# A change to a kernel

A Trainium2 kernel in Tile. Each change is traced through the code before it is run; then its result is given, and at the end why.

## The inputs

From the reference program:

~~~python
kernel_name = 'mk_prb_d2_jaxref_r8_9703f1'
~~~

The reference program's inputs, by name, type and shape:

~~~text
L0_attn_x: float32 [4, 256, 512]
L0_attn_Wq_d: float32 [512, 12]
L0_attn_bq_d: float32 [12]
L0_attn_W_qk: float32 [12, 128]
L0_attn_b_qk: float32 [128]
L0_attn_Wkv_d: float32 [512, 4]
L0_attn_bkv_d: float32 [4]
L0_attn_Wv_u: float32 [4, 512]
L0_attn_bv_u: float32 [512]
L0_attn_Wo: float32 [512, 512]
L0_attn_bo: float32 [512]
L0_ffn_W_gate: float16 [1792, 512]
L0_ffn_W_up: float16 [1792, 512]
L0_ffn_W_down: float16 [512, 1792]
L1_attn_in_proj_w: float32 [512, 2048]
L1_attn_conv_w: float32 [1024, 4]
L1_attn_conv_b: float32 [1024]
L1_attn_x_proj_w: float32 [64, 1024]
L1_attn_dt_proj_w: float32 [1024, 32]
L1_attn_dt_bias: float32 [1024]
L1_attn_A_log: float32 [1024, 16]
L1_attn_D_param: float32 [1024]
L1_attn_out_proj_w: float32 [512, 1024]
L1_attn_dt_ln_w: float32 [32]
L1_attn_B_ln_w: float32 [16]
L1_attn_C_ln_w: float32 [16]
L1_ffn_base_W: float32 [512, 512]
L1_ffn_router_W: float32 [8, 512]
L1_ffn_lora_A: float32 [8, 512, 16]
L1_ffn_lora_B: float32 [8, 16, 512]
~~~

## The kernel

This version passes the check below.

~~~python
from contextlib import ExitStack
import concourse.bass as bass
import concourse.tile as tile
from concourse import mybir
from concourse._compat import with_exitstack
F16 = mybir.dt.float16
F32 = mybir.dt.float32
F32R = mybir.dt.float32r
AF = mybir.ActivationFunctionType
ALU = mybir.AluOpType
AX = mybir.AxisListType
PSUM = bass.MemoryType.PSUM
DRAM = bass.MemoryType.DRAM
P = 128
B, S, D = 4, 256, 512
T = B * S
NTB = T // P
HC = D // P
NH, KVL, QL = 32, 4, 12
M = 1792
MC = M // P
DIN, NST, KC, RK = 1024, 16, 4, 32
DC = DIN // P
NE, LR = 8, 16
NG = 4
NB = P // NG
LN_EPS = 1e-5
RMS_EPS = 1e-6
C_ID, C_REP, C_MK, C_MQ, C_REV, C_BLK, C_END = 0, 128, 256, 260, 264, 280, 344
V_CW, V_CB, V_DB, V_AL, V_D, V_END = 0, 4, 5, 6, 22, 23
@with_exitstack
def block_kernel(
    ctx: ExitStack,
    tc: tile.TileContext,
    x_d: bass.AP,
    cst_d: bass.AP,
    wlat_d: bass.AP,
    wqk_d: bass.AP,
    blat_d: bass.AP,
    wvt_d: bass.AP,
    wo_d: bass.AP,
    bo_d: bass.AP,
    wgu_d: bass.AP,
    wd_d: bass.AP,
    inx_d: bass.AP,
    inz_d: bass.AP,
    vec_d: bass.AP,
    xp_d: bass.AP,
    dtw_d: bass.AP,
    lnw_d: bass.AP,
    ow_d: bass.AP,
    base_d: bass.AP,
    rl_d: bass.AP,
    lb_d: bass.AP,
    out_d: bass.AP,
):
    nc = tc.nc
    mm = nc.tensor.matmul
    ctx.enter_context(tc.manual_schedule())
    keep = ctx.enter_context(tc.tile_pool(name="keep", bufs=1))
    x = keep.tile([P, NTB, D], F32, name="x")
    cst = keep.tile([P, C_END], F32, name="cst")
    def load_block(tb, eng):
        eng.dma_start(x[:, tb, :], x_d[tb * P : (tb + 1) * P, :])
    load_block(0, nc.scalar)
    nc.sync.dma_start(cst, cst_d)
    load_block(1, nc.scalar)
    load_block(2, nc.sync)
    load_block(3, nc.sync)
    ident = cst[:, C_ID : C_ID + P]
    rep = cst[:, C_REP : C_REP + P]
    eps = keep.tile([P, 3], F32, name="eps")
    nc.vector.memset(eps[:, 0:1], LN_EPS)
    nc.vector.memset(eps[:, 1:2], RMS_EPS)
    nc.vector.memset(eps[:, 2:3], -1.0)
    l0 = ctx.enter_context(ExitStack())
    psmm = ctx.enter_context(tc.tile_pool(name="psmm", bufs=3, space=PSUM))
    ps0 = ExitStack()
    pssc = ps0.enter_context(tc.tile_pool(name="pssc", bufs=2, space=PSUM))
    psav = ps0.enter_context(tc.tile_pool(name="psav", bufs=1, space=PSUM))
    att = ExitStack()
    ap1 = att.enter_context(tc.tile_pool(name="att", bufs=1, side="right"))
    wlat = ap1.tile([P, HC, QL + P], F32, name="wlat")
    nc.sync.dma_start(wlat, wlat_d)
    wqk = ap1.tile([QL, 1 + 2 * P], F32, name="wqk")
    nc.sync.dma_start(wqk, wqk_d)
    blat = ap1.tile([P, 3], F32, name="blat")
    nc.sync.dma_start(blat, blat_d)
    mat = l0.enter_context(tc.tile_pool(name="mat", bufs=1))
    m_att = mat.tile([P, 2, D], F32, name="m_att")
    live = {}
    fold = ExitStack()
    make = fold.enter_context(tc.tile_pool(name="fold", bufs=1))
    bo = mat.tile([1, D + P], F32, name="bo")
    idh = ident.rearrange("p (g h r) -> p g h r", g=4, h=4)
    zq = make.tile([P, 4, 4 + P], F32, name="zq")
    nc.gpsimd.memset(zq, 0.0)
    zs = make.tile([40, 4, P], F32, name="zs")
    nc.gpsimd.memset(zs, 0.0)
    zz = make.tile([40, S], F32, name="zz")
    nc.gpsimd.memset(zz, 0.0)
    selq = ap1.tile([P, 4, 4 + P], F32R, name="selq")
    selk = ap1.tile([40, 4, P], F32R, name="selk")
    ks = ap1.tile([40, S], F32R, name="ks")
    mask = ap1.tile([P, 8], F32, name="mask")
    zk = ap1.tile([P, NTB, 56], F32, name="zk")
    nc.gpsimd.memset(zk, 0.0)
    mpl2 = []
    for i in range(2):
        t = ap1.tile([P, 2, 4, 32], F32, name=f"mpl{i}")
        nc.gpsimd.memset(t, 0.0)
        mpl2.append(t)
    def selections():
        zh = zq[:, :, 4:].rearrange("p g (h r) -> p g h r", h=4)
        for r in (0, 8):
            nc.gpsimd.tensor_copy(zh[:, :, :, r : r + 4], idh[:, :, :, 0:4])
        nc.gpsimd.tensor_copy(selq, zq)
        for h4 in range(4):
            for k in range(2):
                nc.gpsimd.tensor_copy(
                    zs[32 * k : 32 * k + 8, h4, 32 * h4 + 8 * k : 32 * h4 + 8 * k + 8].rearrange(
                        "p (a r) -> p a r", a=2
                    ),
                    ident[32 * k : 32 * k + 8, 32 * k : 32 * k + 4].unsqueeze(1)
                    .to_broadcast([8, 2, 4]),
                )
            nc.gpsimd.tensor_copy(
                zs[0:8, h4, 32 * h4 + 16 : 32 * h4 + 24], ident[0:8, 4:5].to_broadcast([8, 8])
            )
        nc.gpsimd.tensor_copy(selk, zs)
        nc.gpsimd.tensor_copy(ks, zz)
    def masks():
        nc.vector.tensor_reduce(
            mask, ident.rearrange("p (h r) -> p r h", h=4)[:, 16:24, :], AX.X, ALU.add
        )
        nc.vector.tensor_scalar_mul(mask, mask, -1.0)
    def fold_load():
        live["wvt"] = ffn.tile([P, 4, P], F32, tag="g", name="wvt", bufs=2)
        nc.sync.dma_start(live["wvt"], wvt_d)
        live["wo"] = ap1.tile([P, 4, D], F32, tag="pe", name="wo", bufs=2)
        nc.sync.dma_start(live["wo"], wo_d)
        nc.sync.dma_start(bo, bo_d)
    def fold_att(hf):
        wvt, wo = live["wvt"], live["wo"]
        pm = psmm.tile([P, D], F32, tag="mm", name="pm")
        for c in range(2):
            mm(pm, lhsT=wvt[:, 2 * hf + c, :], rhs=wo[:, 2 * hf + c, :],
               start=(c == 0), stop=(c == 1 and hf == 1))
        if hf == 0:
            mm(pm, lhsT=bo[:, D : D + P], rhs=bo[:, 0:D], start=False, stop=True)
        nc.scalar.copy(m_att[:, hf, :], pm)
    tok = {}
    def ln_begin(th):
        tok[th] = (
            ap1.tile([P, HC, 512], F32, tag="pe", name="xnT", bufs=2),
            tuple(ffn.tile([P, HC, 512], F32R, tag=f"x{n}", name=f"x{n}") for n in ("hi", "lo")),
            ap1.tile([P, 4, 2], F32, tag="ln_mv", name="mv"),
            ap1.tile([P, 4], F32, tag="ln_rs", name="rs"),
        )
    def ln_stats(th, i):
        mv = tok[th][2]
        st = ap1.tile([P, 6], F32, tag="ln_st", name="st", bufs=2)
        nc.vector.bn_stats(st, x[:, 4 * th + i, :])
        nc.vector.bn_aggr(mv[:, i, :], st)
    def ln_root(th, i, n):
        mv, rs = tok[th][2:]
        nc.scalar.activation(rs[:, i : i + n], mv[:, i : i + n, 1], AF.Sqrt, bias=eps[:, 0:1])
    def ln_scale(th, i, n):
        mv, rs = tok[th][2:]
        nc.vector.reciprocal(rs[:, i : i + n], rs[:, i : i + n])
        for k in range(i, i + n):
            xn = ap1.tile([P, D], F32, tag="ln_xn", name="xn", bufs=2)
            nc.vector.tensor_scalar(
                xn, x[:, 4 * th + k, :], mv[:, k, 0:1], rs[:, k : k + 1], ALU.subtract, ALU.mult
            )
            tok[th, k] = xn
    def ln_turn(th, i):
        xnT, (hi, lo) = tok[th][:2]
        pt = psmm.tile([P, HC, P], F32, tag="mm", name="pt")
        for hc in range(HC):
            nc.tensor.transpose(pt[:, hc, :], tok[th, i][:, hc * P : (hc + 1) * P], ident)
        w = slice(i * P, (i + 1) * P)
        nc.scalar.copy(hi[:, :, w], pt)
        nc.scalar.copy(xnT[:, :, w], pt)
        tok[th, i] = pt
    def ln_rest(th, i):
        hi, lo = tok[th][1]
        w = slice(i * P, (i + 1) * P)
        nc.vector.tensor_tensor(lo[:, :, w], tok[th, i], hi[:, :, w].bitcast(F32), ALU.subtract)
    qs, kms = {}, {}
    def latents(b):
        xnT = tok[b // 2][0][:, :, b % 2 * S : (b % 2 + 1) * S]
        pl = psmm.tile([P, 2, S], F32, tag="mm", name="pl")
        for hc in range(HC):
            mm(pl[:8, 0, :], lhsT=wlat[:, hc, QL : QL + 8], rhs=xnT[:, hc, :],
               start=(hc == 0), stop=(hc == HC - 1))
        kT = ap1.tile([8, S], F32, tag="kT", name="kT")
        nc.scalar.activation(kT, pl[:8, 0, :], AF.Identity, bias=blat[0:8, 2:3])
        nc.scalar.copy(ks[0:8, :], kT)
        nc.vector.tensor_tensor(ks[32:40, :], kT, ks[0:8, :].bitcast(F32), ALU.subtract)
        yield
        pc = psmm.tile([P, 2, S], F32, tag="mm", name="pc")
        for hc in range(HC):
            mm(pc[:QL, 0, :], lhsT=wlat[:, hc, 0:QL], rhs=xnT[:, hc, :],
               start=(hc == 0), stop=(hc == HC - 1))
        cq = ap1.tile([P, 512], F32, tag="rd", name="cq")[:QL, 0:S]
        nc.scalar.activation(cq, pc[:QL, 0, :], AF.Identity, bias=wqk[:, 0:1])
        yield
        km = ap1.tile([P, 4, S], F32R, tag="km", name="km", bufs=2)
        for h in range(2):
            p = psmm.tile([P, 2, S], F32, tag="mm", name="pkm")
            for i in range(2):
                mm(p[:, i, :], lhsT=selk[:, 2 * h + i, :], rhs=ks, start=True, stop=True)
            (nc.scalar.copy if h else nc.vector.tensor_copy)(km[:, 2 * h : 2 * h + 2, :], p)
        kms[b] = km
        yield
        pq = psmm.tile([P, 2, S], F32, tag="mm", name="pq")
        q8 = ap1.tile([P, 2, S], F32, tag="q8", name="q8")
        for hf in range(2):
            mm(pq[:, hf, :], lhsT=wqk[:, 1 + hf * P : 1 + (hf + 1) * P], rhs=cq,
               start=True, stop=True)
        for hf in range(2):
            nc.vector.tensor_scalar(
                q8[:, hf, :], pq[:, hf, :], blat[:, hf : hf + 1], 1.0 / KVL**0.5,
                ALU.add, ALU.mult,
            )
        part = [ap1.tile([P, 2, S], F32R, tag=f"q{n}", name=f"q{n}") for n in ("hi", "lo")]
        nc.scalar.copy(part[0], q8)
        nc.vector.tensor_tensor(part[1], q8, part[0].bitcast(F32), ALU.subtract)
        yield
        pz = psmm.tile([P, 2, 8], F32, tag="mm", name="pz")
        for i in range(2):
            nc.tensor.transpose(pz[:, i, :], kT[:, i * P : (i + 1) * P], ident[0:8, 0:8])
        nc.vector.tensor_copy(zk[:, 2 * b : 2 * b + 2, 24:32], pz)
        yield
        qg = ap1.tile([P, 4, 2, S], F32R, tag="qg", name="qg", bufs=2)
        qs[b] = qg
        for gq in range(4):
            p = psmm.tile([P, 2, S], F32, tag="mm", name="pqg")
            for hf in range(2):
                for k in range(2):
                    mm(p[:, hf, :], lhsT=selq[:, gq, 4 - 4 * k : 4 - 4 * k + P],
                       rhs=part[k][:, hf, :], start=(k == 0), stop=(k == 1))
            (nc.scalar.copy if gq % 2 else nc.vector.tensor_copy)(qg[:, gq], p)
            yield
    def scores_max(b, j):
        gq, hf, qb = j // 4, j // 2 % 2, j % 2
        sc = pssc.tile([P, 2, 512], F32, tag="sc", name="sc")
        for hp in range(2):
            mm(sc[:, hp, :], lhsT=qs[b][:, gq, hf, qb * P : (qb + 1) * P],
               rhs=kms[b][:, 2 * hp : 2 * hp + 2, :], start=True, stop=True)
        nc.vector.tensor_reduce(
            mpl2[b % 2][:, qb, :, 16 + 2 * gq + hf].rearrange("p (a i) -> p a i", a=2),
            sc.rearrange("p a (i k) -> p a i k", i=2), AX.X, ALU.max,
        )
    def put_max(b):
        pm = psmm.tile([P, S], F32, tag="mm", name="pmT")
        for qb in range(2):
            nc.tensor.transpose(
                pm[:, qb * P : (qb + 1) * P], mpl2[b % 2][:, qb].rearrange("p h r -> p (h r)"),
                ident,
            )
        for gq in range(4):
            for hf in range(2):
                g = 2 * gq + hf
                q = qs[b][:, gq, hf, :]
                nc.vector.scalar_tensor_tensor(
                    q, pm, mask[:, g : g + 1], q.bitcast(F32), ALU.mult, ALU.add
                )
    avs, pes = {}, {}
    def attend(b, k, t):
        c, h4 = k // 4, k % 4
        if t == 0:
            pes[b, k] = ap1.tile([P, 4, 512], F32, tag="pe", name="pe", bufs=2)
        sc = pssc.tile([P, 2, 512], F32, tag="sc", name="scT")
        for j in range(2):
            mm(sc[:, j, :], lhsT=kms[b][:, h4, c * P : (c + 1) * P], rhs=qs[b][:, 2 * t + j],
               start=True, stop=True)
        nc.scalar.activation(pes[b, k][:, 2 * t : 2 * t + 2, :], sc, AF.Exp)
    def weigh(b, k):
        c, h4 = k // 4, k % 4
        if k == 0:
            avs[b] = psav.tile([P, 2, S], F32, tag="av", name="av")
        for gq in range(4):
            mm(avs[b][32 * gq : 32 * gq + 32].rearrange("p a b -> p (a b)"),
               lhsT=zk[:, 2 * b + c, 24 - 8 * h4 : 56 - 8 * h4], rhs=pes[b, k][:, gq, :],
               start=(c == 0 and h4 == 0), stop=(c == 1 and h4 == 3))
    def normalize(b, ff):
        o8 = ap1.tile([P, 2, S], F32, tag="q8", name="o8")
        nc.scalar.copy(o8, avs[b])
        go(ff, 3)
        pd = psmm.tile([P, 2, S], F32, tag="mm", name="pden")
        mm(pd.rearrange("p a b -> p (a b)"), lhsT=rep, rhs=o8.rearrange("p a b -> p (a b)"),
           start=True, stop=True)
        rd = ap1.tile([P, 2, S], F32, tag="rd", name="rd")
        for i in range(2):
            w = slice(i * P, (i + 1) * P)
            nc.vector.reciprocal(rd[:, :, w], pd[:, :, w])
            nc.vector.tensor_tensor(
                o8ns[b // 2][:, :, b % 2 * S + i * P : b % 2 * S + (i + 1) * P],
                o8[:, :, w], rd[:, :, w], ALU.mult,
            )
            if i == 0:
                go(ff, 1)
    o8ns, hids, wgus = {}, {}, {}
    NW = 2 * MC
    def load_w(i):
        if i < 2 * NW:
            t = ffn.tile([P, HC, P], F32R, tag="wgu", name="wgu", bufs=5)
            nc.gpsimd.dma_start(t, wgu_d[i % NW // 2, :, i % 2])
            wgus[i] = t
    def gate_up(th):
        hi, lo = hids[th]
        xs = tok[th][1]
        for m in range(MC):
            for k in range(2):
                i = th * NW + 2 * m + k
                load_w(i + 4)
                if th == 0 and k == 0 and m % 2 == 1:
                    nc.gpsimd.dma_start(wd[:, m - 1 : m + 1, :], wd_d[:, m - 1 : m + 1, :])
                ps = psmm.tile([P, 512], F32, tag="mm", name="pg" if k == 0 else "pu")
                for hc in range(HC):
                    for j in range(2):
                        mm(ps, lhsT=wgus[i][:, hc, :], rhs=xs[j][:, hc, :],
                           start=(hc == 0 and j == 0), stop=(hc == HC - 1 and j == 1))
                    if hc < HC - 1:
                        yield
                if k == 0:
                    g = ffn.tile([P, 512], F32, tag="g", name="g", bufs=2)
                    nc.scalar.activation(g, ps, AF.Silu)
                else:
                    nc.vector.tensor_tensor(g, g, ps, ALU.mult)
                    nc.gpsimd.tensor_copy(hi[:, m, :], g)
                    nc.vector.tensor_tensor(lo[:, m, :], g, hi[:, m, :].bitcast(F32), ALU.subtract)
                yield
    def down(th, i):
        tb = 4 * th + i
        po = psmm.tile([P, D], F32, tag="mm", name="po")
        for hf in range(2):
            mm(po, lhsT=o8ns[th][:, hf, i * P : (i + 1) * P], rhs=m_att[:, hf, :],
               start=(hf == 0), stop=False)
        yield
        for m in range(MC):
            for j in range(2):
                mm(po, lhsT=hids[th][j][:, m, i * P : (i + 1) * P], rhs=wd[:, m, :],
                   start=False, stop=(m == MC - 1 and j == 1))
            if m < MC - 1 or th:
                yield
        nc.vector.tensor_tensor(x[:, tb, :], x[:, tb, :], po, ALU.add)
        yield
    def go(gen, n=1000):
        for _ in range(n):
            if next(gen, 1) == 1:
                break
    def hidden(th):
        o8ns[th] = hid.tile([P, 2, 512], F32, tag="o8n", name="o8n")
        hids[th] = tuple(
            hid.tile([P, MC, 512], F32R, tag=f"h{n}", name=f"h{n}") for n in ("hi", "lo")
        )
    def attention(b, ff, after, first, step, side=()):
        put_max(b)
        go(ff, first)
        side = list(side)
        for k in range(8):
            attend(b, k, 0)
            go(ff, 1)
            attend(b, k, 1)
            go(ff, 1)
            if after:
                scores_max(b + 1, 2 * k)
            if k:
                weigh(b, k - 1)
            if after:
                scores_max(b + 1, 2 * k + 1)
            go(ff, step - 2)
            if side:
                f, *args = side.pop(0)
                f(*args)
        go(ff, 1)
        weigh(b, 7)
        go(ff, 1)
        normalize(b, ff)
    ffn = att.enter_context(tc.tile_pool(name="ffn", bufs=1, side="right"))
    nc.scalar.preload_act_table_set("sqrt_and_others")
    selections()
    fold.close()
    for i in range(4):
        load_w(i)
    ln_begin(0)
    for i in range(2):
        ln_stats(0, i)
        ln_root(0, i, 1)
    for i in range(4):
        ln_scale(0, i, 1)
        ln_turn(0, i)
        if i < 2:
            ln_stats(0, i + 2)
            ln_root(0, i + 2, 1)
        if i:
            ln_rest(0, i - 1)
    ln_rest(0, 3)
    fold_load()
    for tb in range(4, NTB):
        load_block(tb, nc.sync)
    hid = l0.enter_context(tc.tile_pool(name="hid", bufs=1))
    wd = hid.tile([P, MC, D], F32R, name="wd")
    hidden(0)
    ff = gate_up(0)
    masks()
    first, second = latents(0), latents(1)
    for _ in range(9):
        go(first, 1)
        go(ff, 1)
    for j in range(16):
        scores_max(0, j)
        if j in (4, 8):
            fold_att(j // 8)
            go(ff, 1)
        else:
            go(ff, 2 if j % 3 else 1)
        if j % 2 == 1:
            go(second, 1)
    go(second)
    attention(0, ff, True, 8, 4)
    attention(1, ff, False, 8, 2, [(ln_begin, 1)] + [(ln_stats, 1, i) for i in range(4)]
              + [(ln_root, 1, 0, 4), (ln_scale, 1, 0, 2)])
    go(ff)
    ff = (0 for i in range(4) for _ in down(0, i))
    go(ff, 4)
    for i in range(4):
        ln_turn(1, i)
        go(ff, 2)
        if i == 1:
            ln_scale(1, 2, 2)
        ln_rest(1, i)
        go(ff, 1)
    first, second = latents(2), latents(3)
    for _ in range(9):
        go(first, 1)
        go(ff, 1)
    for j in range(16):
        scores_max(2, j)
        go(ff, 2)
        if j % 2 == 1:
            go(second, 1)
    go(second)
    go(ff)
    hidden(1)
    ff = gate_up(1)
    attention(2, ff, True, 10, 4)
    attention(3, ff, False, 10, 4)
    go(ff)
    att.close()
    ps0.close()
    w1 = ctx.enter_context(tc.tile_pool(name="w1", bufs=1, side="right"))
    psx = ctx.enter_context(tc.tile_pool(name="psx", bufs=1, space=PSUM))
    psy = ctx.enter_context(tc.tile_pool(name="psy", bufs=1, space=PSUM))
    psb = ctx.enter_context(tc.tile_pool(name="psb", bufs=1, space=PSUM))
    scr = ctx.enter_context(tc.tile_pool(name="scr", bufs=4, space=DRAM))
    HALF = DC // 2
    NP = DC // 2
    NU = NST // NG
    PER = DC * NU
    xns, xcs, nrms, dts, szs, crows = {}, {}, {}, {}, {}, {}
    def weights(d, c0):
        t = w1.tile([P, 2, HC, P], F32, tag="w_in", name="w_in", bufs=3)
        nc.sync.dma_start(t, d[:, c0 : c0 + 2])
        return t
    w_of = {}
    w_of["x", 0, 0] = weights(inx_d, 0)
    vec = w1.tile([P, DC, V_END], F32, name="vec")
    nc.sync.dma_start(vec, vec_d)
    w_of["x", 0, 1] = weights(inx_d, 2)
    xpw = w1.tile([P, DC, 64], F32, name="xpw")
    nc.sync.dma_start(xpw, xp_d)
    lnw = w1.tile([64, 1], F32, name="lnw")
    nc.sync.dma_start(lnw, lnw_d)
    dtw = w1.tile([RK, DIN], F32, name="dtw")
    nc.sync.dma_start(dtw, dtw_d)
    w_of["x", 0, 2] = weights(inx_d, 4)
    al = w1.tile([P, DC, NG, NST], F32, tag="u", name="al")
    for n in range(NG):
        for k in range(NG):
            nc.sync.dma_start(
                al[n * NB : (n + 1) * NB, :, k, :],
                vec_d[k * NB : (k + 1) * NB, :, V_AL : V_AL + NST],
            )
    aneg = w1.tile([P, DC, NG, NU], F32, name="aneg")
    stack = w1.tile([P, NB], F32, name="stack")
    bcsel = w1.tile([64, 2, NU, P], F32, name="bcsel")
    nc.vector.tensor_copy(
        bcsel.rearrange("p k g (n j) -> p (k g n) j", n=NG),
        ident[0:64, RK : RK + 2 * NST].unsqueeze(2).to_broadcast([64, 2 * NST, NB]),
    )
    nc.vector.tensor_reduce(stack, ident.rearrange("p (n j) -> p j n", n=NG), AX.X, ALU.add)
    dgs = w1.tile([P, DC, P], F32, name="dgs")
    pads = []
    for i in range(2):
        t = w1.tile([P, 2, KC - 1 + S], F32, name=f"pad{i}")
        nc.gpsimd.memset(t[:, :, 0 : KC - 1], 0.0)
        pads.append(t)
    decay = []
    def decay_tile(pool):
        t = pool.tile([P, NG, S], F32, name=f"decay{len(decay)}")
        nc.gpsimd.memset(t[:, :, 0:1], 0.0)
        decay.append(t)
    decay_tile(w1)
    decay_tile(w1)
    ysum = psy.tile([P, S], F32, name="ysum")
    brow = psb.tile([P, NU, S], F32, name="brow")
    def odd(b):
        return act if b % 2 else w1
    def exp_set():
        nc.scalar.preload_act_table_set("natural_log_exp_and_others")
    def norm_stats(b):
        mv = w1.tile([P, 2, 2], F32, tag="mv1", name="mv1", bufs=2)
        for i in range(2):
            st = w1.tile([P, 6], F32, tag="st1", name="st1", bufs=2)
            nc.vector.bn_stats(st, x[:, 2 * b + i, :])
            nc.vector.bn_aggr(mv[:, i, :], st)
        rs = w1.tile([P, 2], F32, tag="rsn", name="rsn", bufs=2)
        nc.scalar.activation(rs, mv[:, :, 1], AF.Sqrt, bias=eps[:, 0:1])
        exp_set()
        live["ln", b] = mv, rs
    def norm_scale(b):
        mv, rs = live["ln", b]
        nc.vector.reciprocal(rs, rs)
        sh = w1.tile([P, 2], F32, tag="sh1", name="sh1", bufs=2)
        nc.vector.scalar_tensor_tensor(sh, mv[:, :, 0], -1.0, rs, ALU.mult, ALU.mult)
        out = []
        for i in range(2):
            t = w1.tile([P, D], F32, tag="xnt", name="xnt", bufs=2)
            nc.scalar.activation(t, x[:, 2 * b + i, :], AF.Identity, bias=sh[:, i : i + 1],
                                 scale=rs[:, i : i + 1])
            out.append(t)
        live["xnt", b] = out
    def norm_turn(b, i):
        pt = psmm.tile([P, HC, P], F32, tag="mm", name="pt")
        for hc in range(HC):
            nc.tensor.transpose(pt[:, hc, :], live["xnt", b][i][:, hc * P : (hc + 1) * P], ident)
        live["pt", b, i] = pt
    def norm_copy(b, i):
        if i == 0:
            xns[b] = odd(b).tile([P, HC, S], F32, tag="xn1T", name="xn1T")
        nc.scalar.copy(xns[b][:, :, i * P : (i + 1) * P], live["pt", b, i])
    def px_mm(b, p, i):
        if i == 0:
            live["px", b, p] = psmm.tile([P, 2, S], F32, tag="mm", name="px")
        w, px = w_of["x", b, p], live["px", b, p]
        for hc in range(HC):
            mm(px[:, i, :], lhsT=w[:, i, hc, :], rhs=xns[b][:, hc, :],
               start=(hc == 0), stop=(hc == HC - 1))
    def conv_in(b, p):
        px = live["px", b, p]
        nc.scalar.copy(pads[p % 2][:, :, KC - 1 :], px)
        for i in range(2):
            v = vec[:, 2 * p + i, :]
            nc.scalar.activation(px[:, i, :], px[:, i, :], AF.Identity, bias=v[:, V_CB : V_CB + 1],
                                 scale=v[:, V_CW + KC - 1 : V_CW + KC])
    def conv_taps(b, p):
        if p == 0:
            xcs[b] = odd(b).tile([P, DC, S], F32, tag="xc", name="xc")
        px = live["px", b, p]
        for k in range(KC - 1):
            for i in range(2):
                nc.vector.scalar_tensor_tensor(
                    px[:, i, :] if k < KC - 2 else xcs[b][:, 2 * p + i, :],
                    pads[p % 2][:, i, k : k + S],
                    vec[:, 2 * p + i, V_CW + k : V_CW + k + 1],
                    px[:, i, :], ALU.mult, ALU.add,
                )
    def conv_silu(b, z=None):
        nc.scalar.activation(xcs[b], xcs[b], AF.Silu)
        if z is not None:
            gate_silu(*z)
        else:
            exp_set()
    def pp_mm(b, h):
        if h == 0:
            live["pp"] = psmm.tile([P, 2, S], F32, tag="mm", name="pp")
        for c in range(h * HALF, (h + 1) * HALF):
            mm(live["pp"][:64, 0, :], lhsT=xpw[:, c, :], rhs=xcs[b][:, c, :],
               start=(c == 0), stop=(c == DC - 1))
    def pp_square(b):
        pp = live["pp"]
        sq = w1.tile([64, S], F32, tag="sq", name="sq")
        nc.scalar.activation(sq, pp[:64, 0, :], AF.Square)
        mm(pp[:64, 1, :], lhsT=cst[:64, C_BLK : C_BLK + 64], rhs=sq, start=True, stop=True)
        live["rs"] = w1.tile([64, S], F32, tag="sq", name="rs1")
        nc.scalar.activation(live["rs"], pp[:64, 1, :], AF.Sqrt, bias=eps[:64, 1:2])
        exp_set()
    def pp_norm(b):
        rs = live["rs"]
        nc.vector.reciprocal(rs, rs)
        nrms[b] = w1.tile([64, S], F32, tag="nrm", name="nrm")
        nc.vector.scalar_tensor_tensor(
            nrms[b], live["pp"][:64, 0, :], lnw[:, 0:1], rs, ALU.mult, ALU.mult
        )
    def b_rows(b, i):
        for g in (2 * i, 2 * i + 1):
            mm(brow[:, g, :], lhsT=bcsel[:, 0, g, :], rhs=nrms[b], start=True, stop=True)
    def c_rows(b, i):
        pc = psmm.tile([P, 2, S], F32, tag="mm", name="pcr")
        for j in range(2):
            mm(pc[:, j, :], lhsT=bcsel[:, 1, 2 * i + j, :], rhs=nrms[b], start=True, stop=True)
        if i == 0:
            crows[b] = odd(b).tile([P, NU, S], F32, tag="cr", name="cr")
        nc.scalar.copy(crows[b][:, 2 * i : 2 * i + 2, :], pc)
    def step_in(b, h, q):
        if q == 0:
            dts[b, h] = odd(h).tile([P, HALF, S], F32, tag="dt", name="dt")
            live["u"] = w1.tile([P, HALF, S], F32, tag="u", name="u")
        pd = psmm.tile([P, 2, S], F32, tag="mm", name="pdt")
        for i in range(2):
            c = h * HALF + 2 * q + i
            mm(pd[:, i, :], lhsT=dtw[:, c * P : (c + 1) * P], rhs=nrms[b][0:RK, :],
               start=True, stop=True)
        for i in range(2):
            j = 2 * q + i
            db = vec[:, h * HALF + j, V_DB : V_DB + 1]
            nc.scalar.activation(live["u"][:, j, :], pd[:, i, :], AF.Abs, bias=db)
            nc.scalar.activation(dts[b, h][:, j, :], pd[:, i, :], AF.Relu, bias=db)
    def step_exp(b, h, q=slice(0, 4)):
        if q.start == 0:
            live["lw"] = w1.tile([P, HALF, S], F32, tag="lw", name="lw")
            live["e"] = w1.tile([P, HALF, S], F32, tag="e", name="e")
        u, w, e = (live[n][:, q, :] for n in ("u", "lw", "e"))
        nc.scalar.activation(u, u, AF.Exp, scale=-1.0)
        nc.scalar.activation(w, u, AF.Identity, bias=1.0)
        nc.scalar.activation(e, w, AF.Identity, bias=eps[:, 2:3])
        nc.scalar.activation(w, w, AF.Ln)
    def step_out(b, h, q, k):
        s = slice(2 * q, 2 * q + 2)
        e, dt = live["e"][:, s, :], dts[b, h][:, s, :]
        if k == 0:
            nc.gpsimd.tensor_tensor(e, live["u"][:, s, :], e, ALU.subtract)
        elif k == 1:
            nc.gpsimd.tensor_tensor(e, e, live["lw"][:, s, :], ALU.add)
        else:
            nc.gpsimd.tensor_tensor(dt, dt, e, ALU.add)
            send("dt", b, 2 * h + q, dt)
    def step_x(b, p):
        du = w1.tile([P, 2, S], F32, tag="xnt", name="du", bufs=2)
        q = 2 * (p % (NP // 2))
        nc.gpsimd.tensor_tensor(
            du, dts[b, p // (NP // 2)][:, q : q + 2, :], xcs[b][:, 2 * p : 2 * p + 2, :], ALU.mult
        )
        send("du", b, p, du)
    def send(n, b, p, t):
        live[n, b, p] = scr.tile([2, P, S], F32, tag=n, name=f"{n}d")
        nc.sync.dma_start(live[n, b, p].rearrange("c p t -> p c t"), t)
    def spread(n, b, c):
        t = w1.tile([P, NG, S], F32, tag=f"{n}s", name=f"{n}s", bufs=2)
        src = live[n, b, c // 2][c % 2].rearrange("(k j) t -> j k t", k=NG)
        for i in range(NG):
            nc.sync.dma_start(t[i * NB : (i + 1) * NB], src)
        live[n + "s", b, c] = t
    def pz_mm(b, p, i):
        if i == 0:
            live["pz", b, p] = psmm.tile([P, 2, S], F32, tag="mm", name="pz1")
        w, pz = w_of["z", b, p], live["pz", b, p]
        for hc in range(HC):
            mm(pz[:, i, :], lhsT=w[:, i, hc, :], rhs=xns[b][:, hc, :],
               start=(hc == 0), stop=(hc == HC - 1))
    def gate_silu(b, h):
        for q in range(2):
            p = h * (NP // 2) + q
            szs[b, p] = act.tile([P, 2, S], F32, tag="sz", name="sz", bufs=4)
            nc.scalar.activation(szs[b, p], live["pz", b, p], AF.Silu)
        exp_set()
    def decays(u):
        b, c, g = u // PER, u % PER // NU, u % NU
        da = decay[u % len(decay)]
        for k in range(NG):
            nc.scalar.activation(da[:, k, 1:], live["dts", b, c][:, k, 1:], AF.Exp,
                                 scale=aneg[:, c, k, g : g + 1])
    def scan_in(u):
        b, c, g = u // PER, u % PER // NU, u % NU
        bx = psx.tile([P, NG, S], F32, tag="bx", name="bx")
        nc.vector.tensor_tensor(
            bx, brow[:, g, :].unsqueeze(1).to_broadcast([P, NG, S]), live["dus", b, c], ALU.mult
        )
        live["bx"] = bx
    def scan(u, parts=1):
        b, c, g = u // PER, u % PER // NU, u % NU
        da, bx = decay[u % len(decay)], live["bx"]
        h = act.tile([P, NG, S], F32, tag="h", name="h", bufs=2)
        hc = act.tile([P, NG, S], F32, tag="hc", name="hc", bufs=3)
        for k in range(parts):
            n = slice(k * NG // parts, (k + 1) * NG // parts)
            nc.vector.tensor_tensor_scan(
                h[:, n].rearrange("p n t -> p (n t)"), da[:, n].rearrange("p n t -> p (n t)"),
                bx[:, n].rearrange("p n t -> p (n t)"), 0.0, ALU.mult, ALU.add,
            )
            nc.gpsimd.tensor_tensor(
                hc[:, n], h[:, n],
                crows[b][:, g, :].unsqueeze(1).to_broadcast([P, NG // parts, S]), ALU.mult,
            )
        live["hc", u] = hc
    def states_sum(u):
        b, c, g = u // PER, u % PER // NU, u % NU
        hc = live.pop(("hc", u))
        if g == 0:
            mm(ysum, lhsT=dgs[:, c, :], rhs=xcs[b][:, c, :], start=True, stop=False)
        for k in range(NG):
            mm(ysum[k * NB : (k + 1) * NB, :], lhsT=stack, rhs=hc[:, k, :],
               start=False, stop=(g == NU - 1))
    def close_chunk(b, c):
        nc.vector.tensor_tensor(
            xcs[b][:, c, :], ysum, szs[b, c // 2][:, c % 2, :], ALU.mult
        )
    def router(b, i):
        if i == 0:
            live["ml"] = act.tile([P, 2, NE + P], F32, tag="ml", name="ml")
        pr = psmm.tile([P, NE + P], F32, tag="mm", name="pr")
        for hc in range(HC):
            mm(pr, lhsT=xns[b][:, hc, i * P : (i + 1) * P], rhs=rl[:, hc, :],
               start=(hc == 0), stop=(hc == HC - 1))
        nc.scalar.copy(live["ml"][:, i, :], pr)
    m1 = w1.tile([P, 2], F32, name="m1")
    b2 = w1.tile([P, 2], F32, name="b2")
    ex = w1.tile([P, 2, NE], F32, name="ex")
    sel2 = w1.tile([P, 2, NE], F32, name="sel2")
    rev = cst[:, C_REV : C_REV + 2 * NE].rearrange("p (i e) -> p i e", e=NE)
    def over(v):
        return v.unsqueeze(2).to_broadcast([P, 2, NE])
    def first_of(out, tmp, val, top):
        nc.vector.tensor_reduce(top, val, AX.X, ALU.max)
        nc.vector.tensor_tensor(tmp, val, over(top), ALU.is_equal)
        nc.vector.tensor_tensor(tmp, tmp, rev, ALU.mult)
        nc.vector.tensor_reduce(m1, tmp, AX.X, ALU.max)
        nc.vector.tensor_tensor(out, tmp, over(m1), ALU.is_equal)
    def route_exp(b):
        lg = live["ml"][:, :, 0:NE]
        nc.vector.tensor_reduce(m1, lg, AX.X, ALU.max)
        nc.vector.tensor_tensor(ex, lg, over(m1), ALU.subtract)
        nc.scalar.activation(ex, ex, AF.Exp)
    def route(b):
        w = psx.tile([P, NG, S], F32, tag="bx", name="w")
        m2 = w[:, 0, 0:2]
        sel, best, tmp = (
            w[:, k, 0 : 2 * NE].rearrange("p (i e) -> p i e", e=NE) for k in (1, 2, 3)
        )
        first_of(sel, sel, ex, m2)
        nc.vector.scalar_tensor_tensor(best, sel, -4.0, ex, ALU.mult, ALU.add)
        first_of(sel2, tmp, best, b2)
        nc.vector.tensor_tensor(sel, sel, sel2, ALU.add)
        nc.vector.tensor_tensor(sel, sel, ex, ALU.mult)
        nc.vector.tensor_tensor(m2, m2, b2, ALU.add)
        nc.vector.reciprocal(b2, m2)
        nc.vector.scalar_tensor_tensor(sel, sel, 2.0, over(b2), ALU.mult, ALU.mult)
        mid = act.tile([P, 2, NE, LR], F32, tag="mid", name="mid")
        for i in range(2):
            nc.vector.tensor_tensor(
                mid[:, i], live["ml"][:, i, NE:].rearrange("p (e r) -> p e r", r=LR),
                sel[:, i, :].unsqueeze(2).to_broadcast([P, NE, LR]), ALU.mult,
            )
        live["mid"] = mid
    def expert_turn(b):
        pt = psmm.tile([P, S], F32, tag="mm", name="pt1")
        for i in range(2):
            nc.tensor.transpose(
                pt[:, i * P : (i + 1) * P], live["mid"][:, i].rearrange("p e r -> p (e r)"), ident
            )
        live["mt"] = act.tile([P, S], F32, tag="mt", name="mt")
        nc.scalar.copy(live["mt"], pt)
    def dense(b, i, k):
        if k == 0:
            live["po", b, i] = psmm.tile([P, D], F32, tag="mm", name="po1")
        for hc in (2 * k, 2 * k + 1):
            mm(live["po", b, i], lhsT=xns[b][:, hc, i * P : (i + 1) * P], rhs=bw[:, hc, :],
               start=(hc == 0), stop=False)
    def expert_out(b, i):
        mm(live["po", b, i], lhsT=live["mt"][:, i * P : (i + 1) * P], rhs=lb,
           start=False, stop=False)
    def out_mm(b, i, c):
        mm(live["po", b, i], lhsT=xcs[b][:, c, i * P : (i + 1) * P], rhs=ow[:, c, :],
           start=False, stop=(c == DC - 1))
    def out_x(b, i):
        tb = 2 * b + i
        nc.vector.tensor_tensor(x[:, tb, :], x[:, tb, :], live.pop(("po", b, i)), ALU.add)
        nc.sync.dma_start(out_d[tb * P : (tb + 1) * P, :], x[:, tb, :])
    def load_x(b, p):
        w_of["x", b, p] = weights(inx_d, 2 * p)
    def load_z(b, p):
        w_of["z", b, p] = weights(inz_d, 2 * p)
    norm_stats(0)
    ff = (0 for i in range(4) for _ in down(1, i))
    go(ff, 10)
    norm_scale(0)
    for i in range(2):
        norm_turn(0, i)
        norm_copy(0, i)
    go(ff, 3)
    for p in range(NP):
        for i in range(2):
            px_mm(0, p, i)
        conv_in(0, p)
        conv_taps(0, p)
        if p == 0:
            load_x(0, 3)
            for c in range(DC):
                nc.gpsimd.tensor_scalar(
                    dgs[:, c, :], ident, vec[:, c, V_D : V_D + 1], 1.0, ALU.mult, ALU.mult
                )
        elif p < 3:
            load_z(0, p - 1)
            go(ff, 4 - p)
    conv_silu(0)
    go(ff, 14)
    for n in range(NG):
        w = slice(n * NB, (n + 1) * NB)
        nc.scalar.activation(
            aneg[w], al[w].rearrange("p c k (g n) -> p c k g n", n=NG)[:, :, :, :, n], AF.Exp
        )
    nc.gpsimd.tensor_scalar(aneg, aneg, -1.0, 1.0, ALU.mult, ALU.mult)
    pp_mm(0, 0)
    pp_mm(0, 1)
    pp_square(0)
    pp_norm(0)
    go(ff, 11)
    for q in range(2):
        step_in(0, 0, q)
        step_exp(0, 0, slice(2 * q, 2 * q + 2))
        for k in range(3):
            step_out(0, 0, q, k)
        spread("dt", 0, q)
        step_x(0, q)
        spread("du", 0, q)
    for i in range(2):
        b_rows(0, i)
        c_rows(0, i)
    go(ff, 4 * (MC + 2) - 44)
    scan_in(0)
    l0.close()
    act = ctx.enter_context(tc.tile_pool(name="act", bufs=1))
    decay_tile(act)
    bw = act.tile([P, HC, D], F32, name="bw")
    rl = act.tile([P, HC, NE + P], F32, name="rl")
    lb = act.tile([P, D], F32, name="lb")
    ow = act.tile([P, DC, D], F32, name="ow")
    nc.sync.dma_start(rl, rl_d)
    nc.sync.dma_start(bw, base_d)
    nc.sync.dma_start(lb, lb_d)
    nc.sync.dma_start(ow, ow_d)
    at = {}
    def put(b, s, f, *a):
        at.setdefault(b * PER + s, []).append((f, a))
    for b in range(B):
        nxt = b + 1
        if b:
            for c in range(DC):
                put(b, c // 2, out_mm, b - 1, 1, c)
            put(b, 5, out_x, b - 1, 1)
            put(b, 3, dense, b - 1, 0, 0)
            put(b, 4, dense, b - 1, 0, 1)
            put(b, 4, expert_out, b - 1, 0)
            for c in range(DC):
                put(b, 5 + c // 2, out_mm, b - 1, 0, c)
            put(b, 10, out_x, b - 1, 0)
        else:
            for p in range(2):
                for i in range(2):
                    put(b, p, pz_mm, b, p, i)
            put(b, 2, gate_silu, b, 0)
        put(b, 1, step_in, b, 1, 0)
        put(b, 2, step_in, b, 1, 1)
        put(b, 3, step_exp, b, 1)
        for q in range(2):
            for k in range(3):
                put(b, 5 + 3 * q + k, step_out, b, 1, q, k)
        for p in (2, 3):
            put(b, 3 * p + 2, step_x, b, p)
        for c in range(2, DC):
            put(b, 4 * c - 6, spread, "dt", b, c)
            put(b, 4 * c - 4, spread, "du", b, c)
        put(b, 10, load_z, b, 2)
        put(b, 12, load_z, b, 3)
        for p in (2, 3):
            for i in range(2):
                put(b, 9 + 2 * p + i, pz_mm, b, p, i)
        if nxt == B:
            put(b, 17, gate_silu, b, 1)
        else:
            put(b, 1, norm_stats, nxt)
            put(b, 2, norm_scale, nxt)
            put(b, 5, norm_turn, nxt, 0)
            put(b, 6, norm_copy, nxt, 0)
            put(b, 6, norm_turn, nxt, 1)
            put(b, 7, norm_copy, nxt, 1)
            for p in range(NP):
                put(b, 2 + 2 * p, load_x, nxt, p)
                for i in range(2):
                    put(b, 8 + 2 * p + i, px_mm, nxt, p, i)
                put(b, 10 + 2 * p, conv_in, nxt, p)
                put(b, 11 + 2 * p, conv_taps, nxt, p)
            put(b, 18, conv_silu, nxt, (b, 1))
            put(b, 19, pp_mm, nxt, 0)
            put(b, 20, pp_mm, nxt, 1)
            put(b, 21, pp_square, nxt)
            put(b, 22, pp_norm, nxt)
            put(b, 23, step_in, nxt, 0, 0)
            put(b, 24, step_in, nxt, 0, 1)
            put(b, 24, step_exp, nxt, 0)
            for q in range(2):
                for k in range(3):
                    put(b, 25 + 3 * q + k, step_out, nxt, 0, q, k)
            put(b, 26, load_z, nxt, 0)
            put(b, 28, load_z, nxt, 1)
            for p in range(2):
                for i in range(2):
                    put(b, 28 + 2 * p + i, pz_mm, nxt, p, i)
            put(nxt, 0, gate_silu, nxt, 0)
            put(b, 28, spread, "dt", nxt, 0)
            put(b, 28, step_x, nxt, 0)
            put(b, 29, spread, "du", nxt, 0)
            put(b, 25, c_rows, nxt, 0)
            put(b, 25, c_rows, nxt, 1)
            put(b, 30, b_rows, nxt, 0)
            put(b, 31, spread, "dt", nxt, 1)
            put(b, 31, step_x, nxt, 1)
            put(nxt, 0, b_rows, nxt, 1)
            put(nxt, 0, spread, "du", nxt, 1)
        e = 0 if nxt < B else -14
        put(b, e + 19, router, b, 0)
        put(b, e + 20, router, b, 1)
        put(b, e + 21, route_exp, b)
        put(b, e + 22, route, b)
        put(b, e + 24, expert_turn, b)
        if nxt == B:
            put(b, 18, dense, b, 0, 0)
            put(b, 19, dense, b, 0, 1)
            put(b, 19, expert_out, b, 0)
            e = -6
        put(b, e + 26, dense, b, 1, 0)
        put(b, e + 27, dense, b, 1, 1)
        put(b, e + 27, expert_out, b, 1)
    total = B * PER
    late = []
    decays(0)
    decays(1)
    for u in range(total + 2):
        if u + 2 < total:
            decays(u + 2)
        for f, a in at.get(u, ()):
            f(*a)
        if u < total:
            if u:
                scan_in(u)
        last = u - 2
        if last >= 0 and last % NU == NU - 1:
            c = last % PER // NU
            close_chunk(last // PER, c)
            if last // PER == B - 1:
                late.append(c)
        if u < total:
            scan(u, 1 if u < total - 1 else 4)
            if u == 0:
                go(ff)
        if late and u >= total - PER + 22:
            c = late.pop(0)
            for i in range(2):
                out_mm(B - 1, i, c)
        if 1 <= u <= total:
            states_sum(u - 1)
    for i in range(2):
        for c in late:
            out_mm(B - 1, i, c)
        out_x(B - 1, i)
def _layout(i):
    import numpy as np
    def f32(shape):
        return np.zeros(shape, np.float32)
    def chunked(w, n=P):
        return w.reshape(-1, n, w.shape[1]).transpose(1, 0, 2)
    row = np.arange(P)
    hh, r, h4 = row // 8, row % 8, (row // 8) % 4
    cst = f32((P, C_END))
    cst[:, C_ID : C_ID + P] = np.eye(P)
    cst[:, C_REP : C_REP + P] = (r[:, None] == 4) & (hh[:, None] == hh[None, :])
    mask = h4[:, None] == np.arange(4)[None, :]
    cst[:, C_MK : C_MK + 4] = mask
    cst[:, C_MQ : C_MQ + 4] = np.where(r[:, None] == 4, -1.0, 1.0) * mask
    cst[:, C_REV : C_REV + 2 * NE] = np.tile(np.arange(NE, 0, -1), 2)[None, :]
    for a, z in ((0, RK), (RK, RK + NST), (RK + NST, RK + 2 * NST)):
        cst[a:z, C_BLK + a : C_BLK + z] = 1.0 / (z - a)
    wlat = f32((D, QL + P))
    wlat[:, :QL] = i["L0_attn_Wq_d"]
    wqk = f32((QL, 1 + 2 * P))
    wqk[:, 0] = i["L0_attn_bq_d"]
    blat = f32((P, 3))
    w4 = i["L0_attn_W_qk"].reshape(QL, 2, 16, KVL)
    b4 = i["L0_attn_b_qk"].reshape(2, 16, KVL)
    for k in range(KVL):
        wlat[:, QL + k :: 8] = i["L0_attn_Wkv_d"][:, k : k + 1]
        wqk[:, 1 + k :: 8] = w4[:, :, :, k].reshape(QL, 32)
        blat[k::8, 0:2] = b4[:, :, k].T
        blat[k::8, 2] = i["L0_attn_bkv_d"][k]
    blat[4::8, 2] = 1.0
    blat[5::8, 2] = 1.0
    wvt = f32((NH, 16, 16, 8))
    wv = i["L0_attn_Wv_u"].reshape(KVL, NH, 16)
    for h in range(NH):
        wvt[h, :, h % 16, :KVL] = wv[:, h, :].T
        wvt[h, :, h % 16, KVL] = i["L0_attn_bv_u"][h * 16 : (h + 1) * 16]
    bo = f32((1, D + P))
    bo[0, :D] = i["L0_attn_bo"]
    bo[0, D + 5] = 1.0
    wgu = np.stack([i["L0_ffn_W_gate"], i["L0_ffn_W_up"]])
    wgu = wgu.reshape(2, MC, P, HC, P).transpose(1, 4, 0, 3, 2)
    w_in = i["L1_attn_in_proj_w"].reshape(HC, P, 2, DC, P).transpose(2, 1, 3, 0, 4)
    vec = np.concatenate(
        [i["L1_attn_conv_w"], i["L1_attn_conv_b"][:, None], i["L1_attn_dt_bias"][:, None],
         i["L1_attn_A_log"], i["L1_attn_D_param"][:, None]], axis=1,
    )
    lora_a = i["L1_ffn_lora_A"].transpose(1, 0, 2).reshape(D, NE * LR)
    return {
        "x": i["L0_attn_x"].reshape(T, D),
        "cst": cst,
        "wlat": chunked(wlat),
        "wqk": wqk,
        "blat": blat,
        "wvt": wvt.reshape(4, P, P).transpose(1, 0, 2),
        "wo": chunked(i["L0_attn_Wo"]),
        "bo": bo,
        "wgu": wgu,
        "wd": chunked(i["L0_ffn_W_down"].T),
        "inx": w_in[0],
        "inz": w_in[1],
        "vec": chunked(vec),
        "xp": chunked(i["L1_attn_x_proj_w"].T),
        "dtw": i["L1_attn_dt_proj_w"].T,
        "lnw": np.concatenate(
            [i["L1_attn_dt_ln_w"], i["L1_attn_B_ln_w"], i["L1_attn_C_ln_w"]]
        )[:, None],
        "ow": chunked(i["L1_attn_out_proj_w"].T),
        "base": chunked(i["L1_ffn_base_W"].T),
        "rl": chunked(np.concatenate([i["L1_ffn_router_W"].T, lora_a], axis=1)),
        "lb": i["L1_ffn_lora_B"].reshape(NE * LR, D),
    }
def kernel(**inputs):
    import numpy as np
    import concourse.bacc as bacc
    from concourse.bass_utils import run_bass_kernel_spmd
    laid = _layout({k: np.asarray(v) for k, v in inputs.items()})
    nc = bacc.Bacc("TRN2", target_bir_lowering=False, num_devices=1)
    arrays, args = {}, []
    for name, a in laid.items():
        a = np.ascontiguousarray(a)
        arrays[f"in_{name}"] = a
        args.append(
            nc.dram_tensor(f"in_{name}", a.shape, mybir.dt.from_np(a.dtype), kind="ExternalInput").ap()
        )
    args.append(nc.dram_tensor("out_0", (T, D), F32, kind="ExternalOutput").ap())
    with tile.TileContext(nc) as tc:
        block_kernel(tc, *args)
    r = run_bass_kernel_spmd(nc, [arrays], core_ids=[0])
    return r.results[0]["out_0"].reshape(B, S, D)
~~~

## The check

Each version is built for the chip and then run in the instruction-level simulator with its race detector on. The run must end, and the outputs must be finite and agree with the reference within bounds. A version can fail by a data race, a semaphore race, a deadlock, NaN or inf, wrong values, a read of memory that it has not written, or a refusal by the build. The simulator fills memory that was never written with NaN and refuses most reads of bytes that still belong to an earlier tile. Tile gives a tile its slot at its first write; tiles of one tag take their slots in the order in which the code first writes them, while other ready work may be reordered; a deadlock over slots is found when the kernel is built.

## Change 1, to the kernel above

~~~diff
--- before.py
+++ after.py
@@ -507,7 +507,7 @@
     decay_tile(w1)
     decay_tile(w1)
     ysum = psy.tile([P, S], F32, name="ysum")
-    brow = psb.tile([P, NU, S], F32, name="brow")
+    brow = [psb.tile([P, 2, S], F32, name=f"brow{i}") for i in range(2)]
     def odd(b):
         return act if b % 2 else w1
     def exp_set():
@@ -559,7 +559,7 @@
                                  scale=v[:, V_CW + KC - 1 : V_CW + KC])
     def conv_taps(b, p):
         if p == 0:
-            xcs[b] = odd(b).tile([P, DC, S], F32, tag="xc", name="xc")
+            xcs[b] = (act if b % 3 else w1).tile([P, DC, S], F32, tag=f"xc{b % 3}", name="xc")
         px = live["px", b, p]
         for k in range(KC - 1):
             for i in range(2):
@@ -598,7 +598,7 @@
         )
     def b_rows(b, i):
         for g in (2 * i, 2 * i + 1):
-            mm(brow[:, g, :], lhsT=bcsel[:, 0, g, :], rhs=nrms[b], start=True, stop=True)
+            mm(brow[i][:, g % 2, :], lhsT=bcsel[:, 0, g, :], rhs=nrms[b], start=True, stop=True)
     def c_rows(b, i):
         pc = psmm.tile([P, 2, S], F32, tag="mm", name="pcr")
         for j in range(2):
@@ -662,9 +662,8 @@
         for hc in range(HC):
             mm(pz[:, i, :], lhsT=w[:, i, hc, :], rhs=xns[b][:, hc, :],
                start=(hc == 0), stop=(hc == HC - 1))
-    def gate_silu(b, h):
-        for q in range(2):
-            p = h * (NP // 2) + q
+    def gate_silu(b, *ps):
+        for p in ps:
             szs[b, p] = act.tile([P, 2, S], F32, tag="sz", name="sz", bufs=4)
             nc.scalar.activation(szs[b, p], live["pz", b, p], AF.Silu)
         exp_set()
@@ -678,7 +677,7 @@
         b, c, g = u // PER, u % PER // NU, u % NU
         bx = psx.tile([P, NG, S], F32, tag="bx", name="bx")
         nc.vector.tensor_tensor(
-            bx, brow[:, g, :].unsqueeze(1).to_broadcast([P, NG, S]), live["dus", b, c], ALU.mult
+            bx, brow[g // 2][:, g % 2, :].unsqueeze(1).to_broadcast([P, NG, S]), live["dus", b, c], ALU.mult
         )
         live["bx"] = bx
     def scan(u, parts=1):
@@ -824,13 +823,14 @@
         step_exp(0, 0, slice(2 * q, 2 * q + 2))
         for k in range(3):
             step_out(0, 0, q, k)
+        step_x(0, q)
         spread("dt", 0, q)
-        step_x(0, q)
         spread("du", 0, q)
-    for i in range(2):
-        b_rows(0, i)
-        c_rows(0, i)
+    b_rows(0, 0)
+    c_rows(0, 0)
     go(ff, 4 * (MC + 2) - 44)
+    b_rows(0, 1)
+    c_rows(0, 1)
     scan_in(0)
     l0.close()
     act = ctx.enter_context(tc.tile_pool(name="act", bufs=1))
@@ -849,20 +849,22 @@
     for b in range(B):
         nxt = b + 1
         if b:
+            put(b, 0, b_rows, b, 1)
+            put(b, 0, spread, "du", b, 1)
             for c in range(DC):
                 put(b, c // 2, out_mm, b - 1, 1, c)
             put(b, 5, out_x, b - 1, 1)
-            put(b, 3, dense, b - 1, 0, 0)
-            put(b, 4, dense, b - 1, 0, 1)
-            put(b, 4, expert_out, b - 1, 0)
+            put(b, 4, dense, b - 1, 0, 0)
+            put(b, 5, dense, b - 1, 0, 1)
+            put(b, 5, expert_out, b - 1, 0)
             for c in range(DC):
-                put(b, 5 + c // 2, out_mm, b - 1, 0, c)
-            put(b, 10, out_x, b - 1, 0)
+                put(b, 6 + c, out_mm, b - 1, 0, c)
+            put(b, 15, out_x, b - 1, 0)
         else:
             for p in range(2):
                 for i in range(2):
-                    put(b, p, pz_mm, b, p, i)
-            put(b, 2, gate_silu, b, 0)
+                    put(b, 2 * p + i, pz_mm, b, p, i)
+        put(b, 0 if b else 4, gate_silu, b, 0, 1)
         put(b, 1, step_in, b, 1, 0)
         put(b, 2, step_in, b, 1, 1)
         put(b, 3, step_exp, b, 1)
@@ -876,65 +878,67 @@
             put(b, 4 * c - 4, spread, "du", b, c)
         put(b, 10, load_z, b, 2)
         put(b, 12, load_z, b, 3)
-        for p in (2, 3):
+        for p, at_i, at_g in ((2, (14, 15), 16), (3, (19, 21), 23)):
             for i in range(2):
-                put(b, 9 + 2 * p + i, pz_mm, b, p, i)
-        if nxt == B:
-            put(b, 17, gate_silu, b, 1)
-        else:
+                put(b, at_i[i], pz_mm, b, p, i)
+            if p == 3 or nxt == B:
+                put(b, at_g, gate_silu, b, p)
+        if nxt < B:
             put(b, 1, norm_stats, nxt)
             put(b, 2, norm_scale, nxt)
-            put(b, 5, norm_turn, nxt, 0)
-            put(b, 6, norm_copy, nxt, 0)
-            put(b, 6, norm_turn, nxt, 1)
-            put(b, 7, norm_copy, nxt, 1)
+            put(b, 3, norm_turn, nxt, 0)
+            put(b, 4, norm_copy, nxt, 0)
+            put(b, 4, norm_turn, nxt, 1)
+            put(b, 5, norm_copy, nxt, 1)
             for p in range(NP):
-                put(b, 2 + 2 * p, load_x, nxt, p)
+                put(b, 2 * p, load_x, nxt, p)
                 for i in range(2):
-                    put(b, 8 + 2 * p + i, px_mm, nxt, p, i)
-                put(b, 10 + 2 * p, conv_in, nxt, p)
-                put(b, 11 + 2 * p, conv_taps, nxt, p)
-            put(b, 18, conv_silu, nxt, (b, 1))
-            put(b, 19, pp_mm, nxt, 0)
-            put(b, 20, pp_mm, nxt, 1)
-            put(b, 21, pp_square, nxt)
-            put(b, 22, pp_norm, nxt)
-            put(b, 23, step_in, nxt, 0, 0)
-            put(b, 24, step_in, nxt, 0, 1)
-            put(b, 24, step_exp, nxt, 0)
+                    put(b, 6 + 2 * p + i, px_mm, nxt, p, i)
+                put(b, 8 + 2 * p, conv_in, nxt, p)
+                put(b, 9 + 2 * p, conv_taps, nxt, p)
+            put(b, 16, conv_silu, nxt, (b, 2))
+            put(b, 17, pp_mm, nxt, 0)
+            put(b, 18, pp_mm, nxt, 1)
+            put(b, 19, pp_square, nxt)
+            put(b, 20, pp_norm, nxt)
+            put(b, 21, step_in, nxt, 0, 0)
+            put(b, 22, step_in, nxt, 0, 1)
+            put(b, 22, c_rows, nxt, 0)
+            put(b, 23, step_exp, nxt, 0)
+            put(b, 23, c_rows, nxt, 1)
             for q in range(2):
                 for k in range(3):
-                    put(b, 25 + 3 * q + k, step_out, nxt, 0, q, k)
-            put(b, 26, load_z, nxt, 0)
-            put(b, 28, load_z, nxt, 1)
-            for p in range(2):
-                for i in range(2):
-                    put(b, 28 + 2 * p + i, pz_mm, nxt, p, i)
-            put(nxt, 0, gate_silu, nxt, 0)
-            put(b, 28, spread, "dt", nxt, 0)
-            put(b, 28, step_x, nxt, 0)
+                    put(b, 24 + 3 * q + k, step_out, nxt, 0, q, k)
+            put(b, 27, step_x, nxt, 0)
+            put(b, 27, spread, "dt", nxt, 0)
             put(b, 29, spread, "du", nxt, 0)
-            put(b, 25, c_rows, nxt, 0)
-            put(b, 25, c_rows, nxt, 1)
+            put(b, 30, step_x, nxt, 1)
             put(b, 30, b_rows, nxt, 0)
             put(b, 31, spread, "dt", nxt, 1)
-            put(b, 31, step_x, nxt, 1)
-            put(nxt, 0, b_rows, nxt, 1)
-            put(nxt, 0, spread, "du", nxt, 1)
-        e = 0 if nxt < B else -14
-        put(b, e + 19, router, b, 0)
-        put(b, e + 20, router, b, 1)
-        put(b, e + 21, route_exp, b)
-        put(b, e + 22, route, b)
-        put(b, e + 24, expert_turn, b)
-        if nxt == B:
-            put(b, 18, dense, b, 0, 0)
-            put(b, 19, dense, b, 0, 1)
-            put(b, 19, expert_out, b, 0)
-            e = -6
-        put(b, e + 26, dense, b, 1, 0)
-        put(b, e + 27, dense, b, 1, 1)
-        put(b, e + 27, expert_out, b, 1)
+            put(b, 23, load_z, nxt, 0)
+            put(b, 25, load_z, nxt, 1)
+            for k, u in enumerate((27, 28, 29, 31)):
+                put(b, u, pz_mm, nxt, k // 2, k % 2)
+            put(b, 16, router, b, 0)
+            put(b, 20, router, b, 1)
+            put(b, 22, route_exp, b)
+            put(b, 23, route, b)
+            put(b, 24, expert_turn, b)
+            put(b, 25, dense, b, 1, 0)
+            put(b, 26, dense, b, 1, 1)
+            put(b, 27, expert_out, b, 1)
+        else:
+            put(b, 6, router, b, 0)
+            put(b, 7, router, b, 1)
+            put(b, 9, route_exp, b)
+            put(b, 10, route, b)
+            put(b, 12, expert_turn, b)
+            put(b, 17, dense, b, 0, 0)
+            put(b, 18, dense, b, 0, 1)
+            put(b, 18, expert_out, b, 0)
+            put(b, 20, dense, b, 1, 0)
+            put(b, 21, dense, b, 1, 1)
+            put(b, 21, expert_out, b, 1)
     total = B * PER
     late = []
     decays(0)
~~~

### Trace

**Step 1. Hunks in order.**
- `brow`: one [P,4,S] PSUM tile (2 banks) becomes `brow0` and `brow1`, each [P,2,S].
- `conv_taps`: `xcs[b]` goes to tags xc0 (w1; b=0,3), xc1 (act; b=1), xc2 (act; b=2).
- `b_rows` and `scan_in`: index `brow[i][:, g % 2]` and `brow[g // 2][:, g % 2]`.
- `gate_silu(b, *ps)`: takes pair numbers instead of a half.
- Prologue: `step_x` before `spread("dt")`; second rows moved behind `go(ff, 20)`.
- Timetable: most `put` entries move, touching psmm (3 slots), `w_in` (3), `sz` (4), `xn1T`, `xnt`, `dt`, `du`, `ml`, `mt`, `nrm`, `cr`.

**Step 2. brow.** Each half is 2·256·4 = 2048 B, one bank. The tiles carry distinct names and no tag, as `pad0` and `pad1` do. PSUM is 3 (psmm) + 2 (bx) + 1 (ysum) + 2 = 8 banks. g=0,1 write brow[0] slots 0,1; g=2,3 write brow[1] slots 0,1; `scan_in` inverts this correctly. `b_rows(nxt,0)` at 30 comes after `scan_in(29)`, the last use of g=1. Steps 30 and 31 read brow[1], rewritten at the next step 0 after `scan_in(31)`. Batch 0 writes both halves before `scan_in(0)`. Correct batch every time.

**Step 3. SBUF.** Does the third xc (8192 B) fit?
- keep: 16384+1376+32 = 17792.
- w1: w_in 12288, vec 736, xpw 2048, lnw 32, dtw 4096, u 4096, aneg 512, stack 128, bcsel 4096, dgs 4096, pads 4160, decay 8192, small norm tiles 256, xnt 4096, xn1T 4096, xc0 8192, sq and nrm 2048, cr 4096, dt 4096, lw and e 8192, dts and dus 16384, router tiles 192; sum 96128.
- act: decay 4096, bw 8192, rl 2176, lb 2048, ow 16384, xn1T 4096, xc1 and xc2 16384, cr 4096, dt 4096, sz 8192, h 8192, hc 12288, ml 1088, mid 1024, mt 1024; sum 93376.

The total is 207296 B, against the about 208 KiB usable that the Trainium skill's SBUF page gives. It fits by about 5,500 B.

**Step 4. xc lifetimes.** `conv_taps(nxt,0)` at step 9 now precedes the last `out_mm(b-1,0,7)` at 13. With b%3, batches b-1, b, b+1 have distinct buffers. Batch 3 reuses xc0 at batch 2 step 9; batch 0's last read was batch 1 step 13. xc1 is first written in batch 0 step 9, after `act` opens.

**Step 5. gate_silu and sz.** Batch 0: `pz_mm` at 0,1,2,3, gate (0,1) at 4, first `close_chunk` at 5. Pair 2 is gated at 16 and used at 21 and 25; pair 3 is gated at 23 and used at 29 and 33. `conv_silu(nxt,(b,2))` unpacks to `gate_silu(b,2)`. At the next step 0, only (b-1,3) is still live, so two new sz tiles give 3 of 4. Every Silu group ends in `exp_set()`.

**Step 6. Prologue.** ff has 4·16 = 64 yields. The counts 10+3+3+2+14+11+20 = 63 leave the final add for u=0. All `hids` reads come before `l0.close()`. `step_x` needs dts pair q, finished by `step_out` k=2. Rows moved around `go` use a psmm slot beside one ff `po`. Nothing runs short.

**Step 7. psmm, batch 0.** Step 0: ff po, pz0. Step 2: pz0, pz1, pdt = 3. Step 3: pz0, pz1, pt0 = 3. Step 4 gates first, freeing two, then norm_copy0 and norm_turn1. It never needs a fourth.

**Step 8. psmm, batches 1 and 2.** Entry: po(b-1,1), pz0, pz1 = 3; the gate at 0 frees two before any new tile. Step 3: po1, pt0. Step 4: `dense(b-1,0,0)` makes po0, now 3; then norm_copy0, then norm_turn1. Step 5 leaves po0. Steps 8, 10, 12: po0 and two px, the older freed at 9, 11, 13. Step 14: po0, px3, pz2 = 3. Step 15 frees po0 and px3. Step 16: pz2 freed by gate, pr follows. Steps 19–20: pp, pz3, then pr after `pp_norm`. Step 22: pz3 plus pdt, then pcr. Steps 25–31: po(b,1), pz0, pz1 = 3. Counts hold, except that step 4 needs care.

**Step 9. xn1T at step 4.** `norm_copy(nxt,0)` opens a tile in the single slot of xns[b-1] (same parity), but `dense(b-1,0,1)` at step 5 still reads the old one. Is this a cycle? ACT's copy waits for the PE read at 5. PE must first pass `norm_turn(nxt,1)` at 4, which needs a psmm slot: pt0 is held by the blocked copy, po0 by the coming dense, and po1 by `out_x(b-1,1)` at step 5 on DVE. DVE reaches that after `scan_in(4)` and `scan(4)`. These need `brow[0]` from step 30 of the batch before, du from step 0, decays(4) from step 2, and h(2) read by GpSimd. None waits on the blocked copy or turn. out_x's last matmul, c=7, was at 3. So out_x frees po1, turn1 runs, `states_sum(3)` needs hc(3), and dense at 5 frees xn1T. The chain ends without a cycle if engines advance independently; a build demanding strict cross-engine order would not accept it. The earlier version's `load_x(nxt,3)` at 8, with its slot's last reader at 9, already asks for such a forward wait. Batch 0 has no old act tile, so only batches 1 and 2 meet this.

**Step 10. w_in.** Loads at 0,2,4,6; the fourth waits for x0's last read at 7. PE reaches step 7 without any later sync DMA. Batch 0: z00 is last read at 1 and z01 at 3, before loads at 2 and 4. z2 at 10 takes x1 (done at 9); z3 at 12 takes x2 (done at 11). Next z loads at 23 and 25 find free slots; z3's last read is at 21.

**Step 11. dt and du.** dt(nxt,0) is sent at 26 and spread at 27; du(nxt,0) sent 27, spread 29; dt(nxt,1) sent 29; du(nxt,1) sent 30. Spread dts slot at 27: c=6 was last used at 25. `decays(32)` at 30 finds its entry. dus at 29: c=6 ended at 27. At most 4 DRAM tiles per tag are live. u, lw, e are rewritten at 21 and 23, after step_out ends at 10.

**Step 12. Norms and router.** nrm rewritten at 20; old reads ended at 2. cr(nxt) at 22 reuses batch b-1's slot. ml spans 16–23; mt is rewritten at 24 after `expert_out(b-1,0)` at 5. `out_mm(b-1,1,7)` at 3 follows close_chunk at 1.

**Step 13. Last batch.** Router 6,7, route 10, turn 12 (mt(2) last read at 5). po(2,0) ends at 15; dense(3,0) at 17; step 20: po(3,0), pz3, po(3,1) = 3. Late `out_mm` starts at 22, after both expert_outs.

**Step 14. Weighing.** No wrong data or overflow was found. The riskiest new access is `norm_copy(nxt,0)` onto xns[b-1]'s slot ahead of its last reader. `put(b, 5, out_x, b - 1, 1)` closes it by freeing the psmm slot PE needs. The forecast is a pass, with a build-time slot deadlock as the main alternative.

Verdict before the run: it passes the check (chance of passing: 77 in 100).

### Result

The version passed the check.

## Why change 1 passed

A near version deadlocked:

~~~text
DeadlockException: Deadlock detected!
Tile xc_3782 (needed by I-3787, InstTensorScalarPtr from kernel.py::566) is waiting for a slot of tag 'xc' (without tag= or offset=, a tile's tag is its name) of pool 'w1' (bufs=1); all of that tag's slots are held by xc_2332.
If the tiles on a line above must be live at the same time, raise bufs= for their tag or give some of them another tag.
  line 1059, in kernel: with tile.TileContext(nc) as tc:
~~~

From that version to this one:

~~~diff
--- before.py
+++ after.py
@@ -560,5 +560,5 @@
     def conv_taps(b, p):
         if p == 0:
-            xcs[b] = odd(b).tile([P, DC, S], F32, tag="xc", name="xc")
+            xcs[b] = (act if b % 3 else w1).tile([P, DC, S], F32, tag=f"xc{b % 3}", name="xc")
         px = live["px", b, p]
         for k in range(KC - 1):
~~~

The change pulls `conv_taps(nxt, 0)` forward to step 9. It also stretches `put(b, 6 + c, out_mm, b - 1, 0, c)` out to step 13; before, the taps came at 11 and the last of these reads at 8. With nxt = 2, the taps in batch 1 therefore write batch 2's `xc` while batch 0's is still to be read.

In the near version `odd(b)` gives batches 0 and 2 the same one-slot tag in `w1`. Its message says `xc_3782` waits and `xc_2332` holds; likely these are batches 2 and 0. DVE, in order, stops at the last tap. PE must still run the `out_mm` reads through step 13. At the end of step 9 `states_sum(8)` starts a new sum in `ysum`, which must wait for `close_chunk(1, 1)` to read the old one, and DVE has that queued behind the tap. `states_sum(9)` also waits for a scan queued on DVE behind the tap. So the cycle closes.

`tag=f"xc{b % 3}"` removes it. Batch 2 gets its own tile in `act`, and only batch 3 reuses `xc0`, at batch 2 step 9, long after batch 0's last read at batch 1 step 13. The in-order rule holds here because the kernel opens `tc.manual_schedule()` for every engine; the slot rule is from the message. The extra tile fits, at 207296 bytes of about 208 KiB.

On a chip. No chip run of this version is shown, and a pass in the simulator leaves that open.

The trace in hindsight. The forecast was right. Step 4 decided it: it set the taps at step 9 against the read at 13 and closed the overlap with `b % 3`. It did not follow the cycle that a shared tag would make, and the closing step ranked the `xn1T` slot as riskier. Recounted: PSUM is 3+2+1+2 = 8 banks; SBUF is 17792+96128+93376 = 207296; the `go` counts sum to 63 of 64 yields; the `psmm` peaks are 3. Step 9 rested partly on a guess about the builder, "a build demanding strict cross-engine order would not accept it"; the result settles that the forward wait on `xn1T`, released through `out_x(b-1,1)`, is accepted.

To carry over. When a software-pipelined timetable moves a tile's first write earlier or its predecessor's last read later, compare the two steps for every tag they share. If the write comes first, follow the in-order engines and the PSUM slots to see whether the late read can still be reached.
